# A change to a kernel

A Trainium2 kernel in raw Bass. Each change is traced through the code before it is run; then its result is given, and at the end why.

## The inputs

From the reference program:

~~~python
kernel_name = 'mk_decoder_preln_d2_seqx_r8_96b17c'
~~~

The reference program's inputs, by name, type and shape:

~~~text
x: float32 [4, 512, 128]
ctx_1024: float32 [4, 32, 128]
mask_1xSxS2_ff0: float32 [1, 512, 32]
mask_BxS2_bf0: bool [4, 32]
L0_attn_W_in: float32 [128, 4096]
L0_attn_b_in: float32 [4096]
L0_attn_W_out: float32 [1024, 128]
L0_attn_b_out: float32 [128]
L0_xattn_kernel_q: float32 [1, 1, 128, 128]
L0_xattn_kernel_k: float32 [1, 1, 128, 128]
L0_xattn_kernel_v: float32 [1, 1, 128, 128]
L0_xattn_bias_q: float32 [128]
L0_xattn_bias_k: float32 [128]
L0_xattn_bias_v: float32 [128]
L0_ffn_q_w: float32 [128, 128]
L0_ffn_q_b: float32 [128]
L0_ffn_k_w: float32 [128, 64]
L0_ffn_k_b: float32 [64]
L0_ffn_v_w: float32 [128, 64]
L0_ffn_v_b: float32 [64]
L0_ffn_o_w: float32 [128, 128]
L0_ffn_o_b: float32 [128]
L0_ffn_router_w: float32 [128, 8]
L0_ffn_router_b: float32 [8]
L0_ffn_w1: float32 [8, 128, 256]
L0_ffn_b1: float32 [8, 256]
L0_ffn_w2: float32 [8, 256, 128]
L0_ffn_b2: float32 [8, 128]
L1_attn_wq: float32 [128, 1024]
L1_attn_wk: float32 [128, 1024]
L1_attn_wv: float32 [128, 1024]
L1_attn_wo: float32 [1024, 128]
L1_attn_q_norm_w: float32 [1024]
L1_attn_k_norm_w: float32 [1024]
L1_xattn_Wq: float32 [128, 128]
L1_xattn_bq: float32 [128]
L1_xattn_Wkv: float32 [128, 256]
L1_xattn_bkv: float32 [256]
L1_xattn_Wout: float32 [128, 128]
L1_xattn_bout: float32 [128]
L1_ffn_w_gate: float32 [352, 128]
L1_ffn_w_up: float32 [352, 128]
L1_ffn_w_down: float32 [128, 352]
~~~

## The kernel

This version passes the check below. Parts that the changes do not touch are left out, as marked.

~~~python
from contextlib import ExitStack
import numpy as np
import concourse.bass as bass
from concourse import mybir
P = 128
B = 4
S = 512
QT = S // P
CK = 32
BANK = 512
BANKS = 8
H0, E0 = 16, 64
PAIRS = H0 // 2
UNITS = B * PAIRS
EPS0 = 1e-4
HC, KPH, HDC = 16, 4, 8
GROUPS = HC // 4
NE, FE = 8, 256
HD1 = 8
WINDOW = 16
NEG = -1e9
TILES1 = [(0, 128, 0, 0), (128, 112, 112, 1), (240, 112, 224, 1), (352, 112, 336, 1), (464, 48, 384, 2)]
HX, DX = 16, 8
FI = 352
FCH = [(0, 128), (128, 128), (256, 96)]
BLK = 16
ALU = mybir.AluOpType
ACT = mybir.ActivationFunctionType
AX = mybir.AxisListType
F32 = mybir.dt.float32
BF16 = mybir.dt.bfloat16
U32 = mybir.dt.uint32
U8 = mybir.dt.uint8
def constant_columns():
    cols = {}
    part = np.arange(P)
    cols["ident"] = np.eye(P)
    half = part // E0
    cols["pairsum"] = (half[:, None] == half[None, :]).astype(np.float32)
    cols["ones"] = np.ones((P, P))
    row, head = part % 32, part // 32
    term = row // KPH
    q_part = np.array([0, 0, 1, 0, 2, 1, 0, 0])[term]
    k_part = np.array([0, 1, 0, 2, 0, 1, 0, 0])[term]
    for name, which in (("q", q_part), ("k", k_part)):
        cols[f"{name}_less_high"] = -(which >= 1).astype(np.float32)[:, None]
        cols[f"{name}_less_mid"] = -(which == 2).astype(np.float32)[:, None]
    cols["head_rows"] = (head[:, None] == np.arange(4)[None, :]).astype(np.float32)
    cols["eps_w"] = np.full((P, 1), EPS0)
    cols["eps_ln"] = np.full((P, 1), 1e-5)
    cols["eps_rms"] = np.full((P, 1), 1e-6)
    cols["xhead"] = (part[:, None] // DX == np.arange(HX)[None, :]).astype(np.float32)
    vmask = np.zeros((P, 4, P))
    for g in range(4):
        vmask[:, g, :] = (part[None, :] // DX == (4 * g + head)[:, None])
    cols["vhead"] = vmask.reshape(P, -1)
    cols["turn"] = np.tile(np.arange(NE, 0, -1)[None, :], (P, 1))
    return cols
def window_bias():
    slopes = (2.0 ** (-8.0 / HD1)) ** np.arange(HD1)
    out = np.zeros((3, P, HD1, P), np.float32)
    for kind, off in enumerate((0, 16, 80)):
        rel = np.arange(P)[None, :] - off - np.arange(P)[:, None]
        for h in range(HD1):
            out[kind, :, h, :] = np.where((rel > 0) | (rel < -WINDOW), NEG, slopes[h] * rel)
    return out.transpose(1, 0, 2, 3).reshape(P, -1)
def constant_places():
    at, places = 0, {}
    for name, a in constant_columns().items():
        places[name] = (at, a.shape[1])
# ... lines 71 to 77 stand in the diff
    def project_queries(u):
        return [(("QA", u), 1, [("mq_scaled", 2 * u + 1), ("mq_squared", 2 * u + 1)]),
                (("QB", u), 1, [("mq_scaled", 2 * u + 2), ("mq_squared", 2 * u + 2)]),
                (("G", u), 1, [("g_sb", u + 1)])]
    def key_norms(u):
        return [(("k2", u), 1, [("k2_sb", u + 1)])]
    def weighted_values(u):
        return [(("PV", u), 1, [("h_done", u + 1)]), (("RS", u), 1, [("rs_log", u + 1)])]
    jobs += project_keys(0) + project_queries(0) + key_norms(0)
    for u in range(UNITS):
        jobs += [(("S", u, c), 1, [("guarded", 8 * u + c + 1)]) for c in range(8)]
        if u + 1 < UNITS:
            jobs += project_keys(u + 1)
        if u >= 1:
# ... lines 92 to 97 stand in the diff
        if p == 0 and 1 <= b < B:
            jobs += [(("ln", 1, b - 1), 1, [("xt_ready", B + b)])]
    jobs += weighted_values(UNITS - 1) + [(("out0", B - 1), 1, [("x_new", B)])]
    jobs += [(("tb", 1), 1, [("bias_cols", 2)]), (("xmask", 0), 1, [("mask_sb", 1)]), (("ctxT", 0), 1, [("ctxT_sb", 1)]),
             (("xk", 0), 1, [("xk_sb", 1)]), (("xv", 0), 1, [("xv_sum", 1)])]
    jobs += [(("ln", 1, B - 1), 1, [("xt_ready", 2 * B)])]
    jobs += [(("xq", b), 1, [("xq_sb", b + 1)]) for b in range(B)]
    jobs += [(("xs", b), 1, [("xs_relu", b + 1)]) for b in range(B)]
    jobs += [(("xo", b), 1, [("x_new", B + b + 1)]) for b in range(B)]
    jobs += [(("ln", 2, b), 1, [("xt_ready", 2 * B + b + 1)]) for b in range(B)]
    jobs += stage_c_jobs()
    jobs += stage_d_jobs()
    jobs += stage_e_jobs()
    jobs += stage_f_jobs()
    return jobs
def stage_c_jobs():
    jobs = [(("tb", 2), 1, [("expand_cols", 1)])]
    def prepare(w):
        value = [(("cV", w // GROUPS), 1, [("c_v", w // GROUPS + 1)])] if w % GROUPS == 0 else []
        return value + [(("cQ", w), 1, [("c_high", 2 * w + 1)]), (("cK", w), 1, [("c_high", 2 * w + 2)])]
    def maxima(w, i):
        return [(("cS", w, i), 2, [("c_max", 8 * w + i + 1)])]
    def turned_max(w):
        return [(("cM", w), 1, [("c_qm", w + 1)])]
    def back(w):
        b, g = divmod(w, GROUPS)
        return [(("cA", w), 1, [("c_ao", w + 1)])] + (
            [(("cT", b), 1, [("c_aot", b + 1)]), (("cO", b), 1, [("c_mla", b + 1)])] if g == GROUPS - 1 else [])
    last = B * GROUPS - 1
    jobs += prepare(0)
    for i in range(8):
        jobs += maxima(0, i)
    jobs += prepare(1) + turned_max(0)
    for w in range(last + 1):
        for i in range(8):
            if w < last:
                jobs += maxima(w + 1, i)
            jobs += [(("cP", w, i), 2, [("c_exp", 8 * w + i + 1)])]
        if w + 2 <= last:
            jobs += prepare(w + 2)
        if w < last:
            jobs += turned_max(w + 1)
        jobs += [(("cV4", w), 1, [("c_aos", w + 1)])]
        if w:
            jobs += back(w - 1)
    jobs += back(last)
    jobs += [(("rt", 0), 1, [("r_logits", 1)])]
    jobs += [(("gt", i), 1, [("gram_turned", i + 1)]) for i in range(4)]
    jobs += [(("gg", m), 1, [("gram", m + 1)]) for m in range(2)]
    jobs += [(("rc", b), 1, [("r_ct", b + 1)]) for b in range(B)]
    jobs += [(("h1", 0, c), 1, [("h1_ready", c + 1)]) for c in range(2)]
    for i in range(B * NE):
        if i + 1 < B * NE:
            jobs += [(("h1", i + 1, c), 1, [("h1_ready", 2 * (i + 1) + c + 1)]) for c in range(2)]
        if i % NE == 0:
            jobs += [(("b2", i // NE), 1, [("acc_set", i // NE + 1)])]
        jobs += [(("h2", i), 1, [("weighed", i + 1)])]
        b, e = divmod(i, NE)
        if b and e == 3:
            jobs += [(("ln", 3, b - 1), 1, [("xt_ready", 3 * B + b)])]
        if b and e == 5:
            jobs += norm_jobs(b - 1)
    jobs += [(("fW", i), 1, [("f_w", i + 1)]) for i in range(3)]
    return jobs
def norm_jobs(b):
    return [(("z", b, m), 1, [("zy", 2 * b + m + 1)]) for m in range(2)]
def stage_d_jobs():
    jobs = [(("yt", 0, m), 1, [("xqk", m + 1)]) for m in range(2)]
    steps = B * len(TILES1)
    def start(n):
        b, ti = divmod(n, len(TILES1))
        out = []
        if ti == 0:
            for h in range(HD1):
                out += [(("dQ", b, h), 1, [("d_q", HD1 * b + h + 1)]), (("dK", b, h), 1, [("d_k", HD1 * b + h + 1)])]
            if b + 1 < B:
                out += [(("yt", b + 1, m), 1, [("xqk", 2 * (b + 1) + m + 1)]) for m in range(2)]
        return out + [(("dS", n), 2, [("d_biased", n + 1)]), (("dV", n), 2, [("d_v", n + 1)])]
    def finish(n):
        out = [(("dY", n), 2, [("d_y", n + 1)])]
        b, ti = divmod(n, len(TILES1))
        return out + ([(("out1", b), 1, [("x_new", 3 * B + b + 1)])] if ti == len(TILES1) - 1 else [])
    jobs += start(0) + [(("ln", 3, B - 1), 1, [("xt_ready", 4 * B)])] + norm_jobs(B - 1) + start(1)
    for n in range(steps):
# ... lines 182 to 185 left out
        if n >= 8 and (n - 3) % len(TILES1) == 0:
            jobs += [(("ln", 4, n // len(TILES1) - 1), 1, [("xt_ready", 4 * B + n // len(TILES1))])]
        jobs += [(("dT", n), 2, [("d_pt", n + 1)])]
    return jobs + finish(steps - 1)
def stage_e_jobs():
    jobs = [(("eK", 0), 1, [("e_k", 1)])]
    jobs += [(("eV", b), 1, [("e_v4", b + 1)]) for b in range(B)]
    jobs += [(("ln", 4, B - 1), 1, [("xt_ready", 5 * B)])]
# ... lines 194 to 220 left out
    jobs = []
# ... lines 222 to 246 left out
def decoder_kernel(nc, a, out):
    places, n_consts = constant_places()
    placed = place_jobs(psum_jobs())
    with ExitStack() as ctx:
# ... lines 251 to 253 left out
        def sem(name):
            if name not in sems:
                sems[name] = ctx.enter_context(nc.semaphore(name))
            return sems[name]
# ... lines 258 to 458 left out
        for name in ("bv_in", "cols_in", "win_first_in", "out_done", "consts_in", "win_in", "rows_in",
                     "bcast_in", "xw_in", "identb_ready", "bias_cols", "ln_stats", "ln_log", "ln_rstd", "ln_y",
                     "xt_ready", "dve_chain", "mq_scaled", "mq_squared", "k_sb", "ksq", "v_sb", "g_sb",
                     "k2_sb", "guarded", "rooted", "logged", "w_ready", "w_paired", "w_summed", "rs_log",
                     "rs_inv", "gr", "h_done", "x_biased", "x_new", "mask_sb", "xk_sb", "xv_sum", "xv_sb",
# ... lines 464 to 472 left out
        def tensor_c(pe, begin, done, ln_turn):
# ... lines 474 to 479 left out
            def prepare(w):
                b, g = divmod(w, GROUPS)
                if g == 0:
                    pe.wait_ge(sem("xt_ready"), 2 * B + b + 1)
# ... lines 484 to 597 left out
            for i in range(B * NE):
# ... lines 599 to 614 left out
                if early(i, 3) is not None:
                    ln_turn(3, early(i, 3))
# ... lines 617 to 627 left out
        def scalar_c(act, rstd, xt_out):
# ... lines 629 to 686 left out
            for i in range(B * NE):
# ... lines 688 to 692 left out
                if early(i, 1) is not None:
                    act.preload_act_table_set("natural_log_exp_and_others")
                    rstd(3, early(i, 1))
                if early(i, 4) is not None:
                    xt_out(3, early(i, 4))
# ... lines 698 to 715 left out
        def vector_c(dve, link, stats, normalize):
# ... lines 717 to 827 left out
            for i in range(B * NE):
                b, e = divmod(i, NE)
                if early(i, 0) is not None:
                    stats(3, early(i, 0))
                if early(i, 2) is not None:
                    normalize(3, early(i, 2))
# ... lines 834 to 875 left out
        def norms(pe, begin, done, b):
            pe.wait_ge(sem("xt_ready"), 3 * B + b + 1)
# ... lines 878 to 883 left out
        def tensor_d(pe, begin, done, ln_turn):
# ... lines 885 to 934 left out
            ln_turn(3, B - 1)
            norms(pe, begin, done, B - 1)
            start(1)
            for n in range(STEPS1):
# ... lines 939 to 942 left out
                if turn_next(n) is not None:
                    ln_turn(4, turn_next(n))
# ... lines 945 to 957 left out
        def scalar_d(act, rstd, xt_out):
            act.preload_act_table_set("natural_log_exp_and_others")
            rstd(3, B - 1)
# ... lines 961 to 986 left out
            xt_out(3, B - 1)
# ... lines 988 to 990 left out
            for n in range(STEPS1):
                if n:
                    turned(n - 1)
                if stats_next(n - 1) is not None:
                    rstd(4, stats_next(n - 1))
# ... lines 996 to 999 left out
                if turn_next(n) is not None:
                    xt_out(4, turn_next(n))
# ... lines 1002 to 1011 left out
        def vector_d(dve, link, stats, normalize, add_to_stream):
            stats(3, B - 1)
# ... lines 1014 to 1060 left out
            normalize(3, B - 1)
# ... lines 1062 to 1064 left out
            for n in range(STEPS1):
                weights(n)
                if stats_next(n - 2) is not None:
                    normalize(4, stats_next(n - 2))
# ... lines 1069 to 1072 left out
                if stats_next(n) is not None:
                    stats(4, stats_next(n))
# ... lines 1075 to 1077 left out
        def tensor_e(pe, begin, done, ln_turn):
# ... lines 1079 to 1085 left out
            ln_turn(4, B - 1)
            for b in range(B):
                pe.wait_ge(sem("xt_ready"), 4 * B + b + 1)
# ... lines 1089 to 1139 left out
        def scalar_e(act, rstd, xt_out):
# ... lines 1141 to 1145 left out
            rstd(4, B - 1)
            xt_out(4, B - 1)
# ... lines 1148 to 1159 left out
            for n in range(STEPS + 3):
                b, t = divmod(n, QT)
                if t == 1 and b >= 2:
                    rstd(5, b - 2)
# ... lines 1164 to 1181 left out
        def vector_e(dve, link, stats, normalize, add_to_stream):
            stats(4, B - 1)
# ... lines 1184 to 1188 left out
            normalize(4, B - 1)
# ... lines 1190 to 1219 left out
            for n in range(STEPS + 2):
# ... lines 1221 to 1227 left out
                if b >= 2 and t == 0:
                    dve.wait_ge(sem("xb4"), b - 1)
                    add_to_stream(4, b - 2, ("eX", b - 2))
                    stats(5, b - 2)
                if b >= 2 and t == 1:
                    normalize(5, b - 2)
# ... lines 1234 to 1239 left out
            stats(5, B - 1)
# ... lines 1241 to 1247 left out
        def pool_e(pool):
            pool.wait_ge(sem("e_weights_in"), 16 * 6)
            def add_bias(b):
                pool.wait_ge(sem("ln_y"), 4 * B + b + 1)
                pool.tensor_tensor(X[:, b], X[:, b], EW["bias_out"].unsqueeze(1).to_broadcast([P, QT, P]),
                                   ALU.add).then_inc(sem("xb4"), 1)
            for b in range(B - 1):
                add_bias(b)
# ... lines 1256 to 1259 left out
            for n in range(STEPS + 2):
# ... lines 1261 to 1266 left out
                if n == 6:
                    add_bias(B - 1)
# ... lines 1269 to 1345 left out
        def scalar_f(act, rstd):
# ... lines 1347 to 1352 left out
            for n in range(STEPSF):
# ... lines 1354 to 1357 left out
                if n == 0:
                    act.preload_act_table_set("natural_log_exp_and_others")
                    rstd(5, B - 1)
# ... lines 1361 to 1372 left out
        def vector_f(dve, link, normalize):
# ... lines 1374 to 1378 left out
            for n in range(STEPSF):
                if n:
                    hidden(dve, link, n, add)
                if n == 1:
                    normalize(5, B - 1)
# ... lines 1384 to 1450 left out
                              ("bias_out", a["L1_xattn_bout"].partition_broadcast(P))):
                sp.dma_start(EW[name], src).then_inc(sem("e_weights_in"), 16)
            for b in range(B):
                sp.wait_ge(sem("x_final"), QT // 2 * (b + 1))
                sp.dma_start(out[b].rearrange("(t p) d -> p t d", p=P), X[:, b]).then_inc(sem("out_done"), 16)
            sp.wait_ge(sem("out_done"), 16 * B)
        @block.tensor
        def _(pe):
            order = iter(placed)
            def begin(key):
                assert next(order) == key, key
                for name, value in placed[key][3].items():
                    pe.wait_ge(sem(name), value)
                return bank(key)
            def done(mm, key):
                mm.then_inc(full_sem[placed[key][0]], 1)
            def transposes(key, src):
                o = begin(key)
                for t in range(QT):
                    mm = pe.transpose(o[:, t * P:(t + 1) * P], src[:, t, :], ident)
                done(mm, key)
            def ln_turn(k, b):
                pe.wait_ge(sem("ln_y"), k * B + b + 1)
                transposes(("ln", k, b), Y[:, b])
            def wpair(p, kind):
                return WKVG[:, kind, 2 * p:2 * p + 2, :].rearrange("p h e -> p (h e)")
            def project_keys(u):
                b, p = divmod(u, PAIRS)
                o = begin(("K", u))
                done(pe.matmul(o, wpair(p, 0), XT[:, b], start=True, stop=True), ("K", u))
                o = begin(("V", u))
                for kt in range(QT):
                    mm = pe.matmul(o[:, kt * P:(kt + 1) * P], XT[:, b, kt * P:(kt + 1) * P], wpair(p, 1),
                                   start=True, stop=True)
                done(mm, ("V", u))
            def project_queries(u):
                b, p = divmod(u, PAIRS)
                for hd, key in ((0, "QA"), (1, "QB")):
                    o = begin((key, u))
                    w = WQ[:, 2 * p + hd].rearrange("p a e -> p (a e)")
                    done(pe.matmul(o, w, XT[:, b], start=True, stop=True), (key, u))
                o = begin(("G", u))
                done(pe.matmul(o, wpair(p, 2), XT[:, b], start=True, stop=True), ("G", u))
            def key_norms(u):
                o = begin(("k2", u))
                pe.wait_ge(sem("ksq"), 2 * u + 2)
                for kt in range(QT):
                    mm = pe.matmul(o[:, kt * P:(kt + 1) * P], KSQ[:, kt * P:(kt + 1) * P], const("pairsum"),
                                   start=True, stop=True)
                done(mm, ("k2", u))
            def scores(u):
                pe.wait_ge(sem("mq_scaled"), 2 * u + 2)
                pe.wait_ge(sem("mq_squared"), 2 * u + 2)
                pe.wait_ge(sem("k_sb"), 2 * u + 2)
                for c in range(8):
                    hd, kt = divmod(c, QT)
                    o = begin(("S", u, c))
                    done(pe.matmul(o, SK[:, hd, kt * P:(kt + 1) * P], MQ[:, hd, :], start=True, stop=True),
                         ("S", u, c))
            def weighted_values(u):
                pe.wait_ge(sem("w_ready"), 2 * u + 2)
                pe.wait_ge(sem("v_sb"), u + 1)
                o = begin(("PV", u))
                for kt in range(QT):
                    for hd in range(2):
                        mm = pe.matmul(o[hd * 64:hd * 64 + 64, :], VA[:, u % 3, kt, hd * 64:hd * 64 + 64],
                                       D[:, u % 2, hd, kt, :], start=kt == 0, stop=kt == QT - 1)
                done(mm, ("PV", u))
                pe.wait_ge(sem("w_summed"), 2 * u + 2)
                o = begin(("RS", u))
                for hd in range(2):
                    mm = pe.matmul(o[hd * 64:hd * 64 + 64, :], const("ones")[:, 0:64], WSUM[:, u % 2, hd, :],
                                   start=True, stop=True)
                done(mm, ("RS", u))
            def project_out(b):
                pe.wait_ge(sem("h_done"), (b + 1) * PAIRS)
                o = begin(("out0", b))
                for t in range(QT):
                    for p in range(PAIRS):
                        mm = pe.matmul(o[:, t * P:(t + 1) * P], HT[:, b % 2, p, t * P:(t + 1) * P], Wout[:, p, :],
# ... lines 1531 to 1538 stand in the diff
            pe.wait_ge(sem("win_first_in"), 16 * 5)
            pe.wait_ge(sem("xt_ready"), 1)
            project_keys(0)
            project_queries(0)
            key_norms(0)
            for u in range(UNITS):
                scores(u)
                if u == 0:
                    pe.wait_ge(sem("win_in"), 16 * 5)
                if u + 1 < UNITS:
                    project_keys(u + 1)
                if u >= 1:
                    weighted_values(u - 1)
# ... lines 1552 to 1557 stand in the diff
                    project_out((u - 2) // PAIRS)
                if added(u, 2) is not None:
                    ln_turn(1, added(u, 2))
            weighted_values(UNITS - 1)
            project_out(B - 1)
            pe.wait_ge(sem("cols_in"), 16 * len(NCOL))
            o = begin(("tb", 1))
            done(pe.transpose(o[:, 0:N_COLS], NROW[0:N_COLS, :], ident[0:N_COLS, 0:N_COLS]), ("tb", 1))
            pe.wait_ge(sem("xw_in"), 16 * 9)
            transposes(("xmask", 0), MSK)
            o = begin(("ctxT", 0))
            done(pe.transpose(o[:, 0:P], CTX[:], ident), ("ctxT", 0))
            pe.wait_ge(sem("ctxT_sb"), 1)
            o = begin(("xk", 0))
            done(pe.matmul(o[:, 0:P], XK[:, 1, :], CTXT[:], start=True, stop=True), ("xk", 0))
            o = begin(("xv", 0))
            done(pe.matmul(o[:, 0:P], CTXT[:], XK[:, 2, :], start=True, stop=True), ("xv", 0))
            ln_turn(1, B - 1)
            for b in range(B):
                pe.wait_ge(sem("xt_ready"), B + b + 1)
                o = begin(("xq", b))
                done(pe.matmul(o, XK[:, 0, :], XT[:, b], start=True, stop=True), ("xq", b))
            pe.wait_ge(sem("xk_sb"), 1)
            for b in range(B):
                pe.wait_ge(sem("xq_sb"), b + 1)
                o = begin(("xs", b))
                done(pe.matmul(o[b * CK:(b + 1) * CK, :], xkT[:, b * CK:(b + 1) * CK], xqT[:, b],
                               start=True, stop=True), ("xs", b))
            pe.wait_ge(sem("xv_sb"), 1)
            for b in range(B):
                pe.wait_ge(sem("logits"), b + 1)
                o = begin(("xo", b))
                r = slice(b * CK, (b + 1) * CK)
                for t in range(QT):
                    mm = pe.matmul(o[:, t * P:(t + 1) * P], LT[r, b, t * P:(t + 1) * P], xv[r, :],
                                   start=True, stop=True)
                done(mm, ("xo", b))
            for b in range(B):
                ln_turn(2, b)
            tensor_c(pe, begin, done, ln_turn)
            tensor_d(pe, begin, done, ln_turn)
            tensor_e(pe, begin, done, ln_turn)
            tensor_f(pe, begin, done)
        @block.scalar
        def _(act):
            def rstd(k, b, eps="eps_ln"):
                act.wait_ge(sem("ln_stats"), k * B + b + 1)
                act.activation(RSTD[:, b, 0], MV[:, b, :, 1], ACT.Ln, bias=const(eps)).then_inc(sem("ln_log"), 1)
                act.wait_ge(sem("ln_log"), k * B + b + 1)
                act.activation(RSTD[:, b, 1], RSTD[:, b, 0], ACT.Exp, scale=-0.5).then_inc(sem("ln_rstd"), 1)
            def xt_out(k, b):
                full(act, ("ln", k, b))
                act.copy(XT[:, b], bank(("ln", k, b))).then_inc(sem("xt_ready"), 1)
            def squares(u):
                p = u % PAIRS
                for hd, key in ((0, "QA"), (1, "QB")):
                    full(act, (key, u))
                    r = slice(64, 128) if hd == 0 else slice(0, 64)
                    c = 4 * (2 * p + hd)
                    act.activation(MQ[r, hd, :], bank((key, u))[r, :], ACT.Square,
                                   bias=BT0[r, c:c + 1]).then_inc(sem("mq_squared"), 1)
            def root(u, hd):
                act.wait_ge(sem("guarded"), 8 * u + 4 * hd + 4)
                d = D[:, u % 2, hd].rearrange("p k q -> p (k q)")
                act.activation(d, d, ACT.Sqrt).then_inc(sem("rooted"), 1)
            def weights(u):
                act.preload_act_table_set("natural_log_exp_and_others")
                for hd in range(2):
                    d = D[:, u % 2, hd].rearrange("p k q -> p (k q)")
                    act.wait_ge(sem("rooted"), 2 * u + hd + 1)
                    act.activation(d, d, ACT.Ln, bias=const("eps_w")).then_inc(sem("logged"), 1)
                    if hd == 0 and u >= 1:
                        row_sums(u - 1)
                    if hd == 0 and u + 1 < UNITS:
                        squares(u + 1)
                for hd in range(2):
                    d = D[:, u % 2, hd].rearrange("p k q -> p (k q)")
                    act.wait_ge(sem("logged"), 2 * u + hd + 1)
                    act.activation(d, d, ACT.Exp, scale=-2.0).then_inc(sem("w_ready"), 1)
            def row_sums(u):
                full(act, ("RS", u))
                if u >= 1:
                    act.wait_ge(sem("rs_inv"), u)
                act.activation(LR, bank(("RS", u)), ACT.Ln, bias=const("eps_w")).then_inc(sem("rs_log"), 1)
                act.wait_ge(sem("rs_log"), u + 1)
                if u >= 1:
                    act.wait_ge(sem("gr"), u)
# ... lines 1645 to 1660 stand in the diff
                    xt_out(1, added(u, 2))
            row_sums(UNITS - 1)
            full(act, ("xmask", 0))
            act.wait_ge(sem("h_done"), UNITS)
            act.copy(MT, bank(("xmask", 0))).then_inc(sem("mask_sb"), 1)
            full(act, ("ctxT", 0))
            act.copy(CTXT[:], bank(("ctxT", 0))[:, 0:P]).then_inc(sem("ctxT_sb"), 1)
            full(act, ("xk", 0))
            act.wait_ge(sem("bias_cols"), 2)
            c = NCOL["L0_xattn_bias_k"]
            act.activation(xkT, bank(("xk", 0))[:, 0:P], ACT.Relu, bias=BN[:, c:c + 1]).then_inc(sem("xk_sb"), 1)
            rstd(1, B - 1)
            xt_out(1, B - 1)
            c = NCOL["L0_xattn_bias_q"]
            for b in range(B):
                full(act, ("xq", b))
                act.activation(xqT[:, b], bank(("xq", b)), ACT.Relu, bias=BN[:, c:c + 1]).then_inc(sem("xq_sb"), 1)
            for b in range(B):
                full(act, ("xs", b))
                r = slice(b * CK, (b + 1) * CK)
                act.activation(LT[r, b], bank(("xs", b))[r, :], ACT.Relu,
                               scale=float(1 / np.sqrt(P))).then_inc(sem("xs_relu"), 1)
            for b in range(B):
                rstd(2, b)
            for b in range(B):
                xt_out(2, b)
            scalar_c(act, rstd, xt_out)
            scalar_d(act, rstd, xt_out)
            scalar_e(act, rstd, xt_out)
            scalar_f(act, rstd)
        @block.vector
        def _(dve):
            steps = [0]
            def link(ins):
                steps[0] += 1
                ins.then_inc(sem("dve_chain"), 1)
                dve.wait_ge(sem("dve_chain"), steps[0])
            def stats(k, b):
                if k:
                    dve.wait_ge(sem("x_new"), (k - 1) * B + b + 1)
                else:
                    dve.wait_ge(sem(f"x_in{b}"), 16)
                for t in range(QT):
                    ins = dve.bn_stats(STAT[:, b, t, :], X[:, b, t, :])
                link(ins)
                for t in range(QT):
                    ins = dve.bn_aggr(MV[:, b, t, :], STAT[:, b, t, :])
                ins.then_inc(sem("ln_stats"), 1)
            def normalize(k, b):
                dve.wait_ge(sem("ln_rstd"), k * B + b + 1)
                dve.wait_ge(sem("ln_stats"), k * B + b + 1)
                for t in range(QT):
# ... lines 1713 to 1724 stand in the diff
                for hd in range(2):
                    r = slice(hd * 64, hd * 64 + 64)
                    c = 4 * (2 * p + hd) + 1
                    dve.tensor_scalar(SK[r, hd, :], bank(("K", u))[r, :], BT0[r, c:c + 1], None,
                                      ALU.add).then_inc(sem("k_sb"), 1)
                dve.wait_ge(sem("k_sb"), 2 * u + 2)
                for hd in range(2):
                    r = slice(hd * 64, hd * 64 + 64)
                    dve.tensor_tensor(KSQ[r, :], SK[r, hd, :], SK[r, hd, :], ALU.mult).then_inc(sem("ksq"), 1)
                full(dve, ("V", u))
                dve.tensor_tensor(VA[:, u % 3], bank(("V", u)).rearrange("p (k e) -> p k e", k=QT),
                                  BV[:, 2 * p:2 * p + 2, :].rearrange("p h e -> p (h e)").unsqueeze(1)
                                  .to_broadcast([P, QT, P]), ALU.add).then_inc(sem("v_sb"), 1)
            def evacuate_queries(u):
                p = u % PAIRS
                for hd, key in ((0, "QA"), (1, "QB")):
                    full(dve, (key, u))
                    r = slice(hd * 64, hd * 64 + 64)
                    c = 4 * (2 * p + hd)
                    dve.tensor_scalar(MQ[r, hd, :], bank((key, u))[r, :], BT0[r, c:c + 1], -2.0,
                                      ALU.add, ALU.mult).then_inc(sem("mq_scaled"), 1)
            def evacuate_gates(u):
                p = u % PAIRS
                full(dve, ("G", u))
                if u >= 3:
                    dve.wait_ge(sem("gr"), u - 2)
                dve.tensor_scalar(GA[:, u % 3, :], bank(("G", u)), BGP[:, p:p + 1], None, ALU.add
                                  ).then_inc(sem("g_sb"), 1)
            def key_norms(u):
                full(dve, ("k2", u))
                dve.tensor_copy(K2[:, u % 2], bank(("k2", u)).rearrange("p (k h e) -> p k h e", k=QT, h=2)[:, :, :, 0]
                                ).then_inc(sem("k2_sb"), 1)
            def guard(u, c):
                hd, kt = divmod(c, QT)
                if c == 0:
                    dve.wait_ge(sem("k2_sb"), u + 1)
                full(dve, ("S", u, c))
                dve.tensor_scalar(D[:, u % 2, hd, kt, :], bank(("S", u, c)), K2[:, u % 2, kt, hd:hd + 1], 1e-30,
                                  ALU.add, ALU.max).then_inc(sem("guarded"), 1)
            def gated(u):
                full(dve, ("PV", u))
                dve.wait_ge(sem("gr"), u + 1)
                b, p = divmod(u, PAIRS)
                dve.tensor_tensor(HT[:, b % 2, p, :], bank(("PV", u)), GR, ALU.mult).then_inc(sem("h_done"), 1)
            def add_to_stream(k, b, key):
# ... lines 1770 to 1776 stand in the diff
            dve.tensor_copy(BT0[:], bank(("tb", 0))[:, 0:64]).then_inc(sem("bias_cols"), 1)
            dve.wait_ge(sem("bias_cols"), 1)
            kinds = BT0[:].rearrange("p (q h k) -> p h k q", h=2, k=4)
            for hd in range(2):
                r = slice(hd * 64, hd * 64 + 64)
                dve.tensor_copy(BGP[r, :], kinds[r, hd, 3, :])
            dve.memset(SK[64:128, 0, :], 1.0)
            dve.memset(SK[0:64, 1, :], 1.0)
            dve.wait_ge(sem("bias_cols"), 1)
            dve.wait_ge(sem("bv_in"), 16)
            evacuate_keys(0)
            evacuate_queries(0)
            evacuate_gates(0)
            key_norms(0)
            for u in range(UNITS):
                for c in range(4):
                    if c == 0 and u >= 2:
                        full(dve, ("RS", u - 2))
                    guard(u, c)
                for c in range(4, 8):
                    guard(u, c)
                if u + 1 < UNITS:
                    evacuate_keys(u + 1)
                    evacuate_queries(u + 1)
                if u >= 1:
                    gated(u - 1)
# ... lines 1803 to 1808 stand in the diff
                        dve.wait_ge(sem("x_biased"), B)
                    add_to_stream(0, b, ("out0", b))
                    stats(1, b)
                if added(u, 1) is not None:
                    normalize(1, added(u, 1))
            gated(UNITS - 1)
            add_to_stream(0, B - 1, ("out0", B - 1))
            full(dve, ("tb", 1))
            dve.tensor_copy(BN[:, 0:N_COLS], bank(("tb", 1))[:, 0:N_COLS]).then_inc(sem("bias_cols"), 1)
            stats(1, B - 1)
            normalize(1, B - 1)
            expand_weights(dve, link)
            full(dve, ("xv", 0))
            dve.tensor_tensor(xtmp, bank(("xv", 0))[:, 0:P], BXV[:], ALU.add).then_inc(sem("xv_sum"), 1)
            dve.wait_ge(sem("xv_sum"), 1)
            dve.tensor_scalar(xv, xtmp, 0.0, None, ALU.max).then_inc(sem("xv_sb"), 1)
            dve.wait_ge(sem("mask_sb"), 1)
            for b in range(B):
                r = slice(b * CK, (b + 1) * CK)
                dve.wait_ge(sem("xs_relu"), b + 1)
                dve.tensor_tensor(LT[r, b], LT[r, b], MT[r, :], ALU.add).then_inc(sem("logits"), 1)
            for b in range(B):
                full(dve, ("xo", b))
                dve.scalar_tensor_tensor(out=X[:, b], in0=bank(("xo", b)).rearrange("p (t d) -> p t d", t=QT),
                                         scalar=0.0, in1=X[:, b], op0=ALU.max, op1=ALU.add
                                         ).then_inc(sem("x_new"), 1)
                stats(2, b)
            for b in range(B):
                normalize(2, b)
            vector_c(dve, link, stats, normalize)
            vector_d(dve, link, stats, normalize, add_to_stream)
            vector_e(dve, link, stats, normalize, add_to_stream)
            vector_f(dve, link, normalize)
        @block.gpsimd
        def _(pool):
            pool.memset(QKROW[:], 0.0).then_inc(sem("row_set"), 1)
            pool.wait_ge(sem("row_set"), 1)
            pool.memset(QKROW[:, GROUPS:].rearrange("o g (j r) -> o (g j) r", r=32)[:, :, 24:27], 1.0
                        ).then_inc(sem("row_set"), 1)
            def sum_weights(u):
                for hd in range(2):
                    n = 2 * u + hd
                    pool.wait_ge(sem("w_ready"), n + 1)
                    if n:
                        pool.wait_ge(sem("w_summed"), n)
                    pool.tensor_tensor(WPAIR, D[:, u % 2, hd, 0:2], D[:, u % 2, hd, 2:4], ALU.add
                                       ).then_inc(sem("w_paired"), 1)
                    pool.wait_ge(sem("w_paired"), n + 1)
                    if u >= 2:
                        full(pool, ("RS", u - 2))
                    pool.tensor_tensor(WSUM[:, u % 2, hd], WPAIR[:, 0], WPAIR[:, 1], ALU.add).then_inc(sem("w_summed"), 1)
            def scale_gates(u):
                pool.wait_ge(sem("rs_inv"), u + 1)
                pool.wait_ge(sem("g_sb"), u + 1)
                if u >= 1:
# ... lines 1864 to 1878 stand in the diff
                pool.memset(t, 0.0).then_inc(sem("c_init"), 1)
            pool_c(pool)
            pool_e(pool)
def kernel(**inputs):
    import numpy as _np
    import concourse.bacc as _bacc
    from concourse import mybir as _mybir
    from concourse.bass_utils import run_bass_kernel_spmd as _run
    nc = _bacc.Bacc("TRN2", target_bir_lowering=False, num_devices=1)
    given = dict(inputs)
    given["consts"] = _np.concatenate([c.astype(_np.float32) for c in constant_columns().values()], axis=1)
    given["window_bias"] = window_bias()
    arrays, aps = {}, {}
    for name, value in given.items():
        v = _np.ascontiguousarray(value)
        arrays[f"in_{name}_dram"] = v
        aps[name] = nc.dram_tensor(f"in_{name}_dram", v.shape, _mybir.dt.from_np(v.dtype), kind="ExternalInput").ap()
    result = nc.dram_tensor("out_0_dram", (B, S, P), _mybir.dt.float32, kind="ExternalOutput").ap()
    decoder_kernel(nc, aps, result)
    r = _run(nc, [arrays], core_ids=[0])
    return r.results[0]["out_0_dram"]
~~~

## The check

Each version is built for the chip and then run in the instruction-level simulator with its race detector on. The run must end, and the outputs must be finite and agree with the reference within bounds. A version can fail by a data race, a semaphore race, a deadlock, NaN or inf, wrong values, a read of memory that it has not written, or a refusal by the build. The simulator fills memory that was never written with NaN and refuses most reads of bytes that still belong to an earlier tile.

## Change 1, to the kernel above

~~~diff
--- before.py
+++ after.py
@@ -71,7 +71,7 @@
         at += a.shape[1]
     return places, at
 def psum_jobs():
-    jobs = [(("ln", 0, b), 1, [("xt_ready", b + 1)]) for b in range(B)]
+    jobs = [(("ln", 0, 0), 1, [("xt_ready", 1)])]
     jobs += [(("tb", 0), 1, [("bias_cols", 1)])]
     def project_keys(u):
         return [(("K", u), 1, [("k_sb", 2 * u + 2)]), (("V", u), 1, [("v_sb", u + 1)])]
@@ -92,6 +92,8 @@
             jobs += weighted_values(u - 1)
         if u + 1 < UNITS:
             jobs += project_queries(u + 1) + key_norms(u + 1)
+        if 1 <= u < B:
+            jobs += [(("ln", 0, u), 1, [("xt_ready", u + 1)])]
         if u >= 2 and (u - 2) % PAIRS == PAIRS - 1:
             jobs += [(("out0", (u - 2) // PAIRS), 1, [("x_new", (u - 2) // PAIRS + 1)])]
         b, p = divmod(u - 3, PAIRS)
@@ -1531,8 +1533,7 @@
                                        start=p == 0, stop=p == PAIRS - 1)
                 done(mm, ("out0", b))
             pe.wait_ge(sem("consts_in"), 16)
-            for b in range(B):
-                ln_turn(0, b)
+            ln_turn(0, 0)
             pe.wait_ge(sem("rows_in"), 16 * 2)
             o = begin(("tb", 0))
             done(pe.transpose(o[:, 0:64], BROW[:], ident[0:64, 0:64]), ("tb", 0))
@@ -1552,6 +1553,8 @@
                 if u + 1 < UNITS:
                     project_queries(u + 1)
                     key_norms(u + 1)
+                if 1 <= u < B:
+                    ln_turn(0, u)
                 if u == 2:
                     pe.wait_ge(sem("bcast_in"), 32)
                 if u >= 2 and (u - 2) % PAIRS == PAIRS - 1:
@@ -1645,16 +1648,18 @@
                 act.activation(RR, LR, ACT.Exp, scale=-1.0).then_inc(sem("rs_inv"), 1)
             act.wait_ge(sem("consts_in"), 16)
             act.preload_act_table_set("natural_log_exp_and_others")
-            for b in range(B):
-                rstd(0, b)
-            for b in range(B):
-                xt_out(0, b)
+            rstd(0, 0)
+            xt_out(0, 0)
             act.wait_ge(sem("bias_cols"), 1)
             squares(0)
             for u in range(UNITS):
                 root(u, 0)
                 root(u, 1)
                 weights(u)
+                if u + 1 < B:
+                    rstd(0, u + 1)
+                if 1 <= u < B:
+                    xt_out(0, u)
                 if added(u, 1) is not None:
                     rstd(1, added(u, 1))
                 if added(u, 2) is not None:
@@ -1713,12 +1718,6 @@
                     ins = dve.tensor_scalar(Y[:, b, t, :], X[:, b, t, :], MV[:, b, t, 0:1],
                                             RSTD[:, b, 1, t:t + 1], ALU.subtract, ALU.mult)
                 ins.then_inc(sem("ln_y"), 1)
-            def layernorm(k):
-                for b in range(B):
-                    stats(k, b)
-                    if b:
-                        normalize(k, b - 1)
-                normalize(k, B - 1)
             def evacuate_keys(u):
                 p = u % PAIRS
                 full(dve, ("K", u))
@@ -1770,7 +1769,8 @@
                 full(dve, key)
                 dve.tensor_tensor(X[:, b], X[:, b], bank(key).rearrange("p (t d) -> p t d", t=QT),
                                   ALU.add).then_inc(sem("x_new"), 1)
-            layernorm(0)
+            stats(0, 0)
+            normalize(0, 0)
             dve.wait_ge(sem("consts_in"), 16)
             dve.tensor_copy(identb[:], ident).then_inc(sem("identb_ready"), 1)
             full(dve, ("tb", 0))
@@ -1803,6 +1803,10 @@
                 if u + 1 < UNITS:
                     evacuate_gates(u + 1)
                     key_norms(u + 1)
+                if u + 1 < B:
+                    stats(0, u + 1)
+                if 1 <= u < B:
+                    normalize(0, u)
                 if u >= 2 and (u - 2) % PAIRS == PAIRS - 1:
                     b = (u - 2) // PAIRS
                     if b == 0:
@@ -1864,15 +1868,16 @@
                     pool.wait_ge(sem("h_done"), u)
                 pool.tensor_tensor(GR, GA[:, u % 3, :], RR, ALU.mult).then_inc(sem("gr"), 1)
             pool.wait_ge(sem("bcast_in"), 32)
-            for b in range(B):
+            def add_bias(b):
                 pool.wait_ge(sem("ln_y"), b + 1)
                 pool.tensor_tensor(X[:, b], X[:, b], Bout[:].unsqueeze(1).to_broadcast([P, QT, P]),
                                    ALU.add).then_inc(sem("x_biased"), 1)
-            pool.wait_ge(sem("x_biased"), B)
             for u in range(UNITS):
                 if u >= 1:
                     scale_gates(u - 1)
                 sum_weights(u)
+                if u < B:
+                    add_bias(u)
             scale_gates(UNITS - 1)
             full(pool, ("out0", B - 1))
             for t in (WX, VC, AOT, TMX):
~~~

### Trace

1. The hunks in order:
- `psum_jobs`: the head of the list keeps only ("ln", 0, 0). ("ln", 0, u) for u = 1..3 goes after `project_queries(u + 1) + key_norms(u + 1)` and before ("out0", ...). PSUM banks shift.
- Tensor: `ln_turn(0, 0)` alone up front; `ln_turn(0, u)` inside units 1..3.
- Scalar: `rstd(0, 0)` and `xt_out(0, 0)` up front; `rstd(0, u + 1)` in units 0..2 and `xt_out(0, u)` in units 1..3, after `weights(u)`. Touches RSTD, XT, ln_log, ln_rstd, xt_ready.
- Vector: `layernorm` is removed; `stats(0, 0)` and `normalize(0, 0)` come first, then `stats(0, u + 1)` and `normalize(0, u)` in the units. Touches STAT, MV, Y, ln_stats, ln_y, dve_chain.
- Pool: `add_bias(u)` after `sum_weights(u)` for u < 4; the self-wait `x_biased >= B` is gone. Touches X.

2. Does the PE order equal the job order, as `assert next(order) == key` demands? Jobs for unit 1: S(1,0..7), K2, V2, PV0, RS0, QA2, QB2, G2, k2(2), ln(0,1). PE: `scores(1)`, `project_keys(2)`, `weighted_values(0)`, `project_queries(2)`, `key_norms(2)`, `ln_turn(0, 1)`. They are equal. At the head, ln(0,0), tb(0), K0, V0 is the sequence on both sides. The guard `1 <= u < B` is identical in both, and `project_out` first appears at u = 9. The assertion holds.

3. Semaphore values. `ln_stats` gets 1 before the loop, then 2, 3, 4 in vector units 0, 1, 2. `rstd(0, b)` waits for b+1. `ln_log` and `ln_rstd` reach 2, 3, 4 in scalar units 0, 1, 2. `ln_y` becomes 2, 3, 4 in vector units 1, 2, 3, and `xt_ready` 2, 3, 4 in scalar units 1, 2, 3. The k = 1 waits start at B+1 = 5. Their stats come after `add_to_stream(0, 0, ...)` at u = 9, so k = 0 is complete at 4 before any fifth increment. Each of these semaphores has one incrementing engine in program order. `link` keeps its own count, and all `dve_chain` increments go through it, so its waits still match.

4. Can unit 0 stall? Scalar: `weights(0)` calls `squares(1)`, needing QA1 and QB1, which PE issues after S(0) and K1/V1. It then waits `ln_stats >= 2`. Vector unit 0: eight guards, evacuations for unit 1, `key_norms(1)`, `stats(0, 1)`. None of these needs scalar work after `rstd(0, 1)`; `full(dve, ("k2", 1))` needs only `ksq`, which is vector's own. Pool: `sum_weights(0)` needs `w_ready` 2, then `add_bias(0)` needs `ln_y` 1, which already stands. Nothing circular appears.

5. Unit 1. Vector: guards, evacuate 2, then `gated(0)` waits `gr >= 1`. Pool passes `add_bias(0)` and runs `scale_gates(0)`, needing `rs_inv` 1 from scalar `weights(1)` -> `row_sums(0)`. That needs RS0, hence `w_summed` 2, made in pool unit 0 before its bias. Vector then does `stats(0, 2)` (ln_stats 3) before `normalize(0, 1)`, which needs `ln_rstd` 2 from scalar unit 0. PE `ln_turn(0, 1)` gets `ln_y` 2. Scalar `rstd(0, 2)` gets ln_stats 3, then `xt_out(0, 1)` reads the turned bank. Pool `add_bias(1)` gets `ln_y` 2. All proceed.

6. Could the ln bank form a cycle? The release of ln(0,1) is xt_ready 2, at the end of scalar unit 1. An S(2,c) may land on that bank and wait. Scalar reaches that increment needing only vector and PE work of unit 1, listed in step 5, none of it dependent on S(2). ln(0,1)'s own bank may wait on an earlier occupant, such as V2, PV0, RS0 or QA2. Those are freed by v_sb, h_done 1, rs_log 1, mq_scaled and mq_squared, all before `xt_out(0, 1)` on their engines. The body of `place_jobs` is left out; this uses only its printed list of releases.

7. Units 2 and 3. Unit 2: guard waits RS0, `gated(1)` needs gr 2 from pool unit 2. Pool is past `add_bias(1)`, because vector's `normalize(0, 1)` precedes its unit 2. Unit 3: no further stats since `u + 1 < B` is false; `normalize(0, 3)` uses ln_rstd 4 from scalar unit 2; `evacuate_gates(4)` waits gr 2, already made. `xt_out(0, 3)` gives xt_ready 4 and `add_bias(3)` gives x_biased 4. From unit 4 the old loop resumes.

8. X in place: can pool's bias meet vector's reads of the same batch? `add_bias(b)` waits `ln_y >= b + 1`, raised by the last instruction of `normalize(0, b)`, which follows the statistics reads (ln_stats waited). ScalarE and VectorE queues are strict FIFO per the Trainium skill's TensorE page. Other batches are disjoint slices. Before the residual add, vector waits `x_biased` at B when b == 0 (u = 9), so every biased X has landed. That also replaces the removed pool self-wait: pool's loop reads none of X afterwards, and its first later touch, in `pool_c`, sits behind ln_y at 2*B+1.

9. XT[:, 1..3]: PE waits only `xt_ready >= 1` explicitly before `project_keys(0)`. Who orders XT[:, 1] before K8? K8 is issued in unit 7. The ln(0,1) bank has a release of xt_ready 2, and `begin` waits for it when that bank is taken again. Units 2..6 hold about 16 jobs each over `BANKS = 8`, so reuse comes long before. XT[:, 2] is first read at K16 in unit 15 and XT[:, 3] at K24 in unit 23, after still more reuse. Were a bank never reused, this would be open, but eight banks carrying eight S jobs per unit make that implausible; the placement itself is unprinted.

10. Other unit buffers do not depend on the shifted banks. D is guarded by `full(dve, ("RS", u - 2))`, MQ by `full(act, (key, u))` after PE's S matmuls (matmuls complete in program order, per the same page), WSUM by pool's wait on RS(u-2), VA by `gated`. RSTD, MV, STAT and Y are indexed by b and not rewritten until k = 1.

11. Activation tables: the new `rstd` follows `weights(u)`, which loads `natural_log_exp_and_others`; Ln and Exp are both in it, and the next Sqrt reloads as in every unit. Operands are the old instructions moved, so legality is unchanged. Is Y or STAT aliased with unit-loop buffers? The allocations are left out; the printed code already normalizes k = 1 into Y amid the loop for batches 0..2, which argues against overlap.

12. Weighing: no fault was met. The riskiest new access is the late XT[:, b] write against PE's K/Q projections, closed by `pe.wait_ge(sem(name), value)` in `begin` with xt_ready u+1. The remaining doubt lies in the unprinted placement and allocations. The forecast is a pass.

Verdict before the run: it passes the check (chance of passing: 90 in 100).

### Result

The version passed the check. It also gave the right result on a Trainium2 chip.

## Why change 1 passed

A near version deadlocked:

~~~text
DeadlockException: Deadlock detected!
simulate(): machine quiescent with 29 timeline(s) still parked — deadlock:
  core 0 I-11803: parked on SemWait { wait: SyncWait { sync_type: semaphore, id: 223, ant_name: Some("rs_inv"), wait_mode: sem_ge_imm, wait_value: Some(1), wait_reg: None }, receive_overhead_ns: 8 }
  core 0 I-149: parked on SemWait { wait: SyncWait { sync_type: semaphore, id: 214, ant_name: Some("g_sb"), wait_mode: sem_ge_imm, wait_value: Some(32), wait_reg: None }, receive_overhead_ns: 0 }
[cut]
~~~

From that version to this one:

~~~diff
--- before.py
+++ after.py
@@ -93,6 +93,6 @@
         if u + 1 < UNITS:
             jobs += project_queries(u + 1) + key_norms(u + 1)
-        if u + 1 < B:
-            jobs += [(("ln", 0, u + 1), 1, [("xt_ready", u + 2)])]
+        if 1 <= u < B:
+            jobs += [(("ln", 0, u), 1, [("xt_ready", u + 1)])]
         if u >= 2 and (u - 2) % PAIRS == PAIRS - 1:
             jobs += [(("out0", (u - 2) // PAIRS), 1, [("x_new", (u - 2) // PAIRS + 1)])]
@@ -1554,6 +1554,6 @@
                     project_queries(u + 1)
                     key_norms(u + 1)
-                if u + 1 < B:
-                    ln_turn(0, u + 1)
+                if 1 <= u < B:
+                    ln_turn(0, u)
                 if u == 2:
                     pe.wait_ge(sem("bcast_in"), 32)
~~~

The easiest place to break is PE's wait for `ln_y` inside the unit loop. PE takes its instructions in order, and `ln_turn(0, u)` blocks on `ln_y >= u + 1`. Vector raises `ln_y` to 2 in `normalize(0, 1)`, late in its unit 1. Before that come the guards of S(1, c), the evacuations for unit 2 and `gated(0)`. Here `if 1 <= u < B: ln_turn(0, u)` puts the wait at the end of PE's unit 1, after all the matmuls those steps need.

The near version had `if u + 1 < B: ln_turn(0, u + 1)`. At the end of unit 0, PE waited for `ln_y >= 2` before issuing `scores(1)`. Vector's `guard(1, 0)` waited for S(1, 0), so `normalize(0, 1)` was never reached: a cycle. Without `guarded`, scalar stops at `root(1, 0)`, never reaches `row_sums(0)`, and `rs_inv` stays 0. The printed park on `rs_inv >= 1` is then likely pool's `scale_gates(0)`, a victim. The `g_sb >= 32` park fits a wait for the last unit's gates; its owner is not named. The rule comes from the code: a blocking wait must not precede, on its queue, work that its own producer needs.

The trace in hindsight. Step 5 decided it: "PE `ln_turn(0, 1)` gets `ln_y` 2", with steps 2 and 4 giving the order on each engine. Recounted: K8, K16 and K24 are issued in units 7, 15 and 23; a middle unit has 8 + 2 + 2 + 4 = 16 jobs; the k = 1 statistics start at unit 9. One step is slightly wrong: step 6 says scalar reaches `xt_ready` 2 "needing only vector and PE work of unit 1", but `gated(0)`, ahead of `normalize(0, 1)`, also waits for pool's `gr` 1 from `scale_gates(0)`. Step 5 lists that wait and it does not depend on S(2), so the conclusion stands. Step 9 rested on the unprinted body of `place_jobs`, step 11 on unprinted allocations. Step 3's claim that every `dve_chain` increment goes through `link` also leans on left-out lines. The pass with the race detector settles these doubts for the simulator; the chip run gave the right result but proves no ordering.

To carry over. When per-batch work is spread through a software-pipelined loop, check for each moved blocking wait that its producer's increment needs nothing the waiting engine issues later, comparing the trip number on every engine.
